# A change to a kernel

A Trainium2 kernel in raw Bass. Each change is traced through the code before it is run; then its result is given, and at the end why.

## The inputs

From the reference program:

~~~python
kernel_name = 'mk_adj_ffn_d1_adj_r2_e188a3'
~~~

The reference program's inputs, by name, type and shape:

~~~text
x: float32 [3327, 128]
adj: float32 [3327, 3327]
L0_gnn_gat_W: float32 [3, 128, 128]
L0_gnn_gat_a: float32 [3, 256, 1]
L0_gnn_edge_Wih: float32 [384, 128]
L0_gnn_edge_Whh: float32 [384, 128]
L0_gnn_edge_bih: float32 [384]
L0_gnn_edge_bhh: float32 [384]
L0_gnn_node_Wih: float32 [384, 128]
L0_gnn_node_Whh: float32 [384, 128]
L0_gnn_node_bih: float32 [384]
L0_gnn_node_bhh: float32 [384]
L0_ffn_gamma: float32 [128]
L0_ffn_beta: float32 [128]
L0_ffn_Wr: float32 [128, 8]
L0_ffn_br: float32 [8]
L0_ffn_W1: float32 [8, 128, 256]
L0_ffn_b1: float32 [8, 256]
L0_ffn_W2: float32 [8, 256, 128]
L0_ffn_b2: float32 [8, 128]
~~~

## The kernel

This version passes the check below. Parts that the changes do not touch are left out, as marked.

~~~python
from contextlib import ExitStack
import concourse.bass as bass
from concourse import mybir
import numpy as np
N = 3327
H = 128
HEADS = 3
TILES = -(-N // 128)
NP = TILES * 128
CHUNK = 512
FIRST = NP % CHUNK
CHUNKS = [(0, FIRST)] + [(c, CHUNK) for c in range(FIRST, NP, CHUNK)]
# ... lines 13 to 25 left out
SETS = ((0, 1), (2, 3), (4,), (5,), (6,))
# ... lines 27 to 95 left out
def graph_layer_kernel(nc, x, x_t, adj_rows, adj_cols, diag, ident_in, sum_parts_in, level_at_in,
# ... lines 97 to 105 left out
    with ctx:
# ... lines 107 to 328 left out
        NCH = len(CHUNKS)
# ... lines 330 to 336 left out
        def due(c, ago):
            return LAST_OF.get(c - ago) if c >= ago else None
        BEYOND = len(CHUNKS) + 1
        POOLED = 6
        LAST_SET = len(SETS) - 1
        LAST_SORTED = LAST_SET - 1
        ROUTED_IN = [bank[4 + g - (LAST_SET - 1)] if g >= LAST_SET - 1 else bank[2] for g in range(len(SETS))]
# ... lines 344 to 524 left out
        def _(pool):
# ... lines 526 to 581 left out
            for c in range(BEYOND + 1):
                if c < POOLED:
                    edge_mixed(c)
                if due(c, 2) in range(LAST_SET):
                    to_experts(due(c, 2))
# ... lines 587 to 594 left out
        def _(act):
# ... lines 596 to 698 left out
            def exponentials_signed():
                for c, (c0, w) in enumerate(CHUNKS):
                    if c < len(k_in):
                        act.wait_ge(k_in[c], 16)
                    for first, end in ((0, SLOT), (SLOT, TILES)):
                        with act.Fori(0, end - first) as t:
                            act.wait_ge(g_y, t + (TILES * c + first + 1))
                            place = wexp[:, 0:2, :, 0:w].rearrange("p b i c -> p (b i) c")
                            nc.scalar.activation(place, place, ACT.Exp, scale=-1.0).then_inc(g_e, 1)
                        if c == 0 and first == 0:
                            keep_rows()
            def exponentials_plain():
                for c, (c0, w) in enumerate(CHUNKS):
                    def tile(t, k):
                        n = TILES * c
                        slot = (n + k) % SLOTS
                        place = wexp[:, slot, LAST, 0:w]
                        act.wait_ge(g_w, t + (n + 1))
                        nc.scalar.activation(place, row_of(c, LAST), ACT.Relu,
                                             bias=h[:, bass.ds(t, 1), H + SCORES + LAST]).then_inc(g_relu, 1)
                        act.wait_ge(g_y, t + (n + 1))
                        both = wexp[:, slot, 0:LAST, 0:w]
                        nc.scalar.activation(both, both, ACT.Exp, bias=shift[:, 0:1], scale=-1.0)
                        act.wait_ge(g_relu, t + (n + 1))
                        nc.scalar.activation(place, place, ACT.Exp, bias=shift[:, 0:1], scale=-1.0).then_inc(g_e, 1)
                    if c < len(k_in):
                        act.wait_ge(k_in[c], 16)
                    if c == 0:
                        tiles_by_four(act, 0, SLOT, tile)
                        keep_rows()
                        tiles_by_four(act, SLOT, TILES, tile)
                    else:
                        tiles_by_four(act, 0, TILES, tile)
            with act.If(signed > 0):
                keep_support(NCH - 1)
                scores_again()
                denominators_signed()
                keep_first_rows()
                exponentials_signed()
            with act.Else():
                keep_support(NCH - 1)
                level_sums_kept()
                exponentials_plain()
            load_table(ACT.Sigmoid)
            act.wait_ge(t_ready, 2)
            def edge_gates(c):
                w = CHUNKS[c][1]
                act.wait_ge(pe_cells, made(c, "gate"))
                if c >= 2:
                    act.wait_ge(dve_cells, celled(c - 2, "mixed"))
                nc.scalar.activation(temporary(c, 1), bank[6][:, 0:w], ACT.Sigmoid, bias=bias[:, 0, 0:1])
                nc.scalar.activation(temporary(c, 2), bank[3][:, 0:w], ACT.Sigmoid, bias=bias[:, 0, 1:2])\
                    .then_inc(act_cells, 1)
            def attention_kept(c):
                act.wait_ge(pe_cells, made(c, "heads"))
                if c >= 2:
                    act.wait_ge(pe_cells, made(c - 2, "node"))
                nc.scalar.activation(temporary(c, 0), bank[7][:, 0:CHUNKS[c][1]], ACT.Copy).then_inc(act_cells, 1)
            def node_gates(c):
                w = CHUNKS[c][1]
                act.wait_ge(pe_cells, made(c, "node"))
                nc.scalar.activation(temporary(c, 4), bank[6][:, 0:w], ACT.Sigmoid, bias=bias[:, 1, 0:1])
                nc.scalar.activation(temporary(c, 5), bank[3][:, 0:w], ACT.Sigmoid, bias=bias[:, 1, 1:2])\
                    .then_inc(act_cells, 1)
            def rows_normed(g):
                act.wait_ge(n_inverse, g + 1)
                for t in range(*OF_SET[g]):
                    last = nc.scalar.activation(
                        rows_out[:, t, :, 0:H], x_kept[:, t, :].unsqueeze(1).broadcast_to([128, 2, H]), ACT.Identity,
                        bias=stats[:, 5, t:t + 1], scale=stats[:, 1, t:t + 1])
                last.then_inc(n_normed, 1)
            def weigh(g):
                t0, t1 = OF_SET[g]
                act.wait_ge(l_gap, g + 1)
                nc.scalar.activation(rows_out[:, t0:t1, 0, H + 1], gap[:, 0:t1 - t0], ACT.Sigmoid)
                nc.scalar.activation(rows_out[:, t0:t1, 1, H + 1], gap[:, 0:t1 - t0], ACT.Sigmoid, scale=-1.0)\
                    .then_inc(l_weights, 1)
            for c in range(BEYOND + 1):
                if c < NCH:
                    edge_gates(c)
# ... lines 779 to 784 stand in the diff
                    nc.scalar.activation(temporary(c, 4), temporary(c, 4), ACT.Tanh).then_inc(act_cells, 1)
                if due(c, 2) == LAST_SET:
# ... lines 787 to 793 stand in the diff
            load_table(ACT.Gelu)
            def last_gelu(e):
                act.wait_ge(m_hid, e + 1)
                if e >= AHEAD + 2:
                    act.wait_ge(m_down, e - 1)
                for a in range(HALVES):
                    at = HID + HALVES * H + a
                    last = nc.scalar.activation(act_of(e)[:, a, :], bank[hidden_in(e) + a][:, 0:CHUNK], ACT.Gelu,
                                                bias=expert_of(e)[:, at:at + 1])
                last.then_inc(m_act, 1)
            for e in range(AHEAD):
                last_gelu(e)
            act.wait_ge(m_turned, GATE_SIDE)
            nc.scalar.activation(last_gates[0:PARTED, :], bank[5][0:PARTED, 0:CHUNK], ACT.Copy)
            nc.scalar.activation(last_bf[0:PARTED, :], bank[5][0:PARTED, 0:CHUNK], ACT.Copy).then_inc(m_input, 1)
            def batch_in(n):
                act.wait_ge(b_turned, n + 1)
                if n >= 3:
                    act.wait_ge(b_hid, n - 2)
                nc.scalar.activation(turned[:, n % 3, :], bank[n % 2][:, 0:BATCH], ACT.Identity, bias=beta_sb,
                                     scale=gamma_sb).then_inc(b_input, 1)
            def batch_gelu(n):
                act.wait_ge(b_hid, n + 1)
                if n >= 3:
                    act.wait_ge(b_down, n - 2)
                for a in range(HALVES):
                    last = nc.scalar.activation(act_h[:, n % 3, a, :], bank[2 + n % 2][:, a * BATCH:(a + 1) * BATCH], ACT.Gelu,
                                                bias=b1_of[a][:, n % NX, :])
                last.then_inc(b_act, 1)
            def batch_kept(n):
                act.wait_ge(b_down, n + 1)
                if n >= 2:
                    act.wait_ge(b_back, n - 1)
                nc.scalar.activation(y_t[:, n % 2, :], bank[4 + n % 2][:, 0:BATCH], ACT.Identity, bias=b2_of[:, n % NX, :])\
                    .then_inc(b_kept, 1)
            act.wait_ge(tables_ready, 1)
            for n in range(-3, BATCHES):
                if n + 3 < BATCHES:
                    batch_in(n + 3)
                if 0 <= n + 2 < BATCHES:
                    batch_gelu(n + 2)
                if 0 <= n + 1 < BATCHES:
                    batch_kept(n + 1)
            for e in range(AHEAD, E):
                last_gelu(e)
            act.wait_ge(m_down, E)
            nc.scalar.activation(last_feat, bank[5][:, 0:CHUNK], ACT.Copy).then_inc(m_input, 1)
        @block.vector
        def _(dve):
            order = InOrder(dve, dve_order)
            roots = []
            def normalise(source, out, done, wait_for):
                for q, tiles in GROUPS:
                    wait_for(q)
                    for t in tiles:
                        last = nc.vector.bn_stats(bn[:, t, :], source(t))
                order.done(last)
                mean, inv, value, spare, variance, again = (stats[:, k, :] for k in (2, 1, 0, 3, 4, 5))
                nc.vector.tensor_tensor(mean, bn[:, :, 1], bn[:, :, 4], ALU.add)
                order.done(nc.vector.tensor_tensor(variance, bn[:, :, 2], bn[:, :, 5], ALU.add))
                nc.vector.tensor_tensor(spare, bn[:, :, 1], bn[:, :, 4], ALU.subtract)
                order.done(nc.vector.tensor_scalar(variance, variance, 1.0 / H, None, ALU.mult))
                order.done(nc.vector.tensor_tensor(spare, spare, spare, ALU.mult))
                nc.vector.tensor_scalar(mean, mean, 0.5, None, ALU.mult)
                order.done(nc.vector.scalar_tensor_tensor(out=variance, in0=spare, scalar=0.25, in1=variance,
                                                          op0=ALU.mult, op1=ALU.add))
                def inverse_root():
                    nc.vector.tensor_scalar(value, variance, EPS, None, ALU.add).then_inc(var_ready, 1)
                    roots.append(1)
                    dve.wait_ge(root_ready, len(roots))
                    order.done(nc.vector.reciprocal(inv, inv))
                    order.done(nc.vector.tensor_tensor(spare, inv, inv, ALU.mult))
                    order.done(nc.vector.tensor_tensor(spare, spare, value, ALU.mult))
                    order.done(nc.vector.tensor_scalar(spare, spare, -0.5, 1.5, ALU.mult, ALU.add))
                    order.done(nc.vector.tensor_tensor(inv, inv, spare, ALU.mult))
                inverse_root()
                for q, tiles in GROUPS:
                    for t in tiles:
                        last = nc.vector.tensor_scalar(out[:, t, :], source(t), mean[:, t:t + 1], inv[:, t:t + 1],
                                                       ALU.subtract, ALU.mult)
# ... lines 874 to 1119 left out
            def products_plain():
# ... lines 1121 to 1139 left out
                for c in range(NCH):
                    for first, end, at in stretches(c):
# ... lines 1142 to 1144 left out
                        if end - first < SLOTS:
                            for t in range(first, end):
                                if t + 1 < TILES:
                                    distance(c, t + 1, t + 1)
                                elif c + 1 < NCH:
# ... lines 1150 to 1207 left out
            def deviations(g):
                t0, t1 = OF_SET[g]
                mean, inv, value, spare, variance, offset = (stats[:, k, t0:t1] for k in (2, 1, 0, 3, 4, 5))
                half = [bn[:, t0:t1, k] for k in range(6)]
                nc.vector.tensor_tensor(mean, half[1], half[4], ALU.add)
                nc.vector.tensor_tensor(variance, half[2], half[5], ALU.add)
                order.done(nc.vector.tensor_tensor(spare, half[1], half[4], ALU.subtract))
                nc.vector.tensor_scalar(variance, variance, 1.0 / H, None, ALU.mult)
                nc.vector.tensor_scalar(mean, mean, 0.5, None, ALU.mult)
                order.done(nc.vector.tensor_tensor(spare, spare, spare, ALU.mult))
                order.done(nc.vector.scalar_tensor_tensor(out=variance, in0=spare, scalar=0.25, in1=variance, op0=ALU.mult,
                                                        op1=ALU.add))
                order.done(nc.vector.tensor_scalar(value, variance, 1.0 + EPS, EPS * EPS, ALU.mult, ALU.add))
                order.done(nc.vector.tensor_copy(spare, value.bitcast(i32)))
                order.done(nc.vector.tensor_scalar(inv.bitcast(i32), spare, -0.5, ROOT_START, ALU.mult, ALU.add))
                for _ in range(ROOT_STEPS):
                    order.done(nc.vector.tensor_tensor(spare, inv, inv, ALU.mult))
                    order.done(nc.vector.scalar_tensor_tensor(out=spare, in0=spare, scalar=-0.5, in1=value, op0=ALU.mult,
                                                            op1=ALU.mult))
                    order.done(nc.vector.scalar_tensor_tensor(out=inv, in0=spare, scalar=1.5, in1=inv, op0=ALU.add,
                                                            op1=ALU.mult))
                nc.vector.scalar_tensor_tensor(out=offset, in0=mean, scalar=-1.0, in1=inv, op0=ALU.mult, op1=ALU.mult)\
                    .then_inc(n_inverse, 1)
# ... lines 1231 to 1233 left out
            def route(g):
                t0, t1 = OF_SET[g]
                nt = t1 - t0
                wide = [128, nt, E]
                codes = iota.unsqueeze(1).broadcast_to(wide)
                logit, rest, hot1, hot2, picked = (shaped(v, g) for v in (logit_f, rest_f, hot1_f, hot2_f, picked_f))
                def largest(values, best, hot):
                    order.done(nc.vector.tensor_reduce(best, values, AX.X, ALU.max))
                    order.done(nc.vector.tensor_tensor(picked, values, best.unsqueeze(2).broadcast_to(wide), ALU.is_equal))
                    order.done(nc.vector.tensor_tensor(picked, picked, codes, ALU.mult))
                    order.done(nc.vector.tensor_reduce(where[:, 0:nt], picked, AX.X, ALU.min))
                    order.done(nc.vector.tensor_tensor(hot, codes, where[:, 0:nt].unsqueeze(2).broadcast_to(wide),
                                                     ALU.is_equal))
                mixed = ROUTED_IN[g][:, 64:64 + nt * E].rearrange("p (t e) -> p t e", e=E)
                dve.wait_ge(l_raw, SETS[g][-1] + 1)
                if g == 0:
                    dve.wait_ge(own_in, 16)
                if g > 0:
                    dve.wait_ge(l_weights, g)
                order.done(nc.vector.tensor_tensor(logit, mixed, diag_of[:, t0:t1].unsqueeze(2).broadcast_to(wide), ALU.mult))
                order.done(nc.vector.tensor_tensor(logit, logit, own_logits[:, t0:t1, :], ALU.add))
                order.done(nc.vector.tensor_tensor(logit, logit, stats[:, 1, t0:t1].unsqueeze(2).broadcast_to(wide),
                                                   ALU.mult))
                order.done(nc.vector.tensor_tensor(logit, logit, br_bc.unsqueeze(1).broadcast_to(wide), ALU.add))
                largest(logit, first[:, 0:nt], hot1)
                order.done(nc.vector.scalar_tensor_tensor(out=rest, in0=hot1, scalar=LOWEST, in1=logit, op0=ALU.mult,
                                                        op1=ALU.add))
                largest(rest, second[:, 0:nt], hot2)
                nc.vector.tensor_tensor(gap[:, 0:nt], first[:, 0:nt], second[:, 0:nt], ALU.subtract).then_inc(l_gap, 1)
                if g == LAST_SET:
                    gates_of_last(g, hot1, hot2, picked, rest)
                    return
                hot = hot_bf[:, 0:nt, :]
                order.done(nc.vector.tensor_tensor(hot, hot1, hot2, ALU.add))
                if g == 0:
                    nc.vector.memset(scans[:, :, 0:8, :], 0.0)
                    nc.vector.memset(run[:, 0, :], 0.0)
                order.done(nc.vector.tensor_copy(scans[:, 0, 8:8 + nt, :], hot))
                b, step = 0, 1
                while step < nt:
                    order.done(nc.vector.tensor_tensor(scans[:, 1 - b, 8:8 + nt, :], scans[:, b, 8:8 + nt, :],
                                                     scans[:, b, 8 - step:8 - step + nt, :], ALU.add))
                    b, step = 1 - b, 2 * step
                nc.vector.tensor_tensor(run[:, (g + 1) % 2, :], run[:, g % 2, :], scans[:, b, 7 + nt, :], ALU.add)\
                    .then_inc(l_hot, 1)
            def gates_of_last(g, hot1, hot2, gates, more):
                t0, t1 = OF_SET[g]
                dve.wait_ge(l_weights, g + 1)
                for k, hot, out_k in ((0, hot1, gates), (1, hot2, more)):
                    order.done(nc.vector.tensor_tensor(
                        out_k, hot, rows_out[:, t0:t1, k, H + 1].unsqueeze(2).broadcast_to([128, t1 - t0, E]), ALU.mult))
                order.done(nc.vector.tensor_tensor(gates, gates, more, ALU.add))
                rounded = hot_bf[:, 0:t1 - t0, :]
                for q in range(SPLIT - 1):
                    order.done(nc.vector.tensor_copy(rounded, gates))
                    order.done(nc.vector.tensor_copy(gate_parts[:, :, q, :], rounded))
                    to = gate_parts[:, :, q + 1, :] if q == SPLIT - 2 else gates
                    last = nc.vector.tensor_tensor(to, gates, gate_parts[:, :, q, :], ALU.subtract)
                    if q < SPLIT - 2:
                        order.done(last)
                last.then_inc(m_gates, 1)
            def place(g):
                t0, t1 = OF_SET[g]
                nt = t1 - t0
                hot1, hot2, picked, rest = (shaped(v, g) for v in (hot1_f, hot2_f, picked_f, rest_f))
                dve.wait_ge(l_rank, g + 1)
                order.done(nc.vector.tensor_tensor(rest, ROUTED_IN[g][:, 128:128 + nt * E].rearrange("p (t e) -> p t e", e=E),
                                                 region.unsqueeze(1).broadcast_to([128, nt, E]), ALU.add))
                for k, hot in enumerate((hot1, hot2)):
                    order.done(nc.vector.tensor_tensor(picked, hot, rest, ALU.mult))
                    order.done(nc.vector.tensor_reduce(slot[:, t0:t1, k], picked, AX.X, ALU.add))
                nc.vector.tensor_copy(slot_at[:, t0:t1, :], slot[:, t0:t1, :]).then_inc(l_slots, 1)
            def batch_tables():
                but_last = [128, BATCHES, E - 1]
                passed, product = (v.rearrange("p (b e) -> p b e", e=E - 1) for v in (passed_f, product_f))
                def over_batches(value):
                    return value.unsqueeze(1).broadcast_to(but_last)
                order.done(nc.vector.tensor_copy(n_expert, ROUTED_IN[LAST_SORTED][:, 400:400 + E]))
                order.done(nc.vector.tensor_scalar(n_expert, n_expert, 1.0 / BATCH, 0.5 - 0.5 / BATCH, ALU.mult, ALU.add))
                order.done(nc.vector.tensor_scalar(ends_a[:, E:2 * E], n_expert, ROUND, ROUND, ALU.add, ALU.subtract))
                nc.vector.tensor_scalar(step_f, ends_a[:, E:2 * E], -float(BATCH), float(NP), ALU.mult, ALU.add)
                now, then = ends_a, ends_b
                for step in (1, 2, 4):
                    order.done(nc.vector.tensor_tensor(then[:, E:2 * E], now[:, E:2 * E], now[:, E - step:2 * E - step], ALU.add))
                    now, then = then, now
                order.done(nc.vector.tensor_tensor(passed, batch_at.unsqueeze(2).broadcast_to(but_last),
                                                   over_batches(now[:, E:2 * E - 1]), ALU.is_ge))
                nc.vector.tensor_reduce(b_expert, passed, AX.X, ALU.add)
                order.done(nc.vector.tensor_tensor(product, passed, over_batches(step_f[:, 0:E - 1]), ALU.mult))
                order.done(nc.vector.tensor_reduce(b_row, product, AX.X, ALU.add))
                order.done(nc.vector.scalar_tensor_tensor(out=b_row, in0=batch_at, scalar=float(BATCH), in1=b_row, op0=ALU.mult,
                                                          op1=ALU.add))
                nc.vector.tensor_copy(expert_i, b_expert)
                nc.vector.tensor_scalar(row_i, b_row, float(E * NP), None, ALU.min).then_inc(tables_ready, 1)
            ROOT_START, ROOT_STEPS = 1597463007.0, 3
            dve.wait_ge(early_in, 16 * (EARLY_LOADS + 4))
            def centre_router():
                dve.wait_ge(l_sums, 1)
                nc.vector.scalar_tensor_tensor(out=router, in0=bank[1][:, 0:E], scalar=-1.0 / H, in1=router, op0=ALU.mult,
                                               op1=ALU.add)
                nc.vector.tensor_tensor(br_bc, br_bc, bank[1][:, E:2 * E], ALU.add).then_inc(l_router, 1)
# ... lines 1335 to 1341 stand in the diff
                    dve.wait_ge(pe_cells, made(c, "cand"))
                    candidate(c, 0, 1, bank[4], bank[5], dve_cells)
                    if c >= POOLED:
                        dve.wait_ge(act_cells, acted(c, "etanh"))
                        dve.wait_ge(n_turned, c - 1)
                        dve.wait_ge(l_raw, c - 1)
                        mix(c, 1)
                if c == 0:
                    centre_router()
                if c == 1:
                    dve.wait_ge(kept_in, 32)
                    nc.vector.memset(each_bf, 1.0)
                    nc.vector.memset(ends_a[:, 0:E], 0.0)
                    nc.vector.memset(ends_b[:, 0:E], 0.0)
                    order.done(nc.vector.tensor_reduce(
                        pick_from[0:PARTED, :], ident[0:PARTED, 0:PARTED].rearrange("p (q e) -> p e q", q=SPLIT), AX.X, ALU.add))
                    nc.vector.tensor_copy(pick, pick_from[0:PARTED, :].unsqueeze(2).broadcast_to([PARTED, E, 128]))
                    order.done(nc.vector.tensor_copy(upper_bf, upper))
                    dve.wait_ge(l_ids, 1)
                if 1 <= c < NCH:
                    nodes_kept(c - 1)
                if c == NCH:
                    nodes_kept(c - 1)
                if due(c, 2) in range(LAST_SET):
                    place(due(c, 2))
                if due(c, 2) == LAST_SORTED:
# ... lines 1368 to 1373 stand in the diff
                    dve.wait_ge(act_cells, acted(c, "ntanh"))
# ... lines 1375 to 1382 stand in the diff
                    .then_inc(b_where, 1)
            def batch_y(n):
                dve.wait_ge(b_back, n + 1)
                if n >= NY:
                    dve.wait_ge(b_out[n % NY], 16 * SIDES * (n // NY))
                for k in range(SIDES):
                    last = nc.vector.tensor_scalar(y_sb[:, n % NY, k, :], bank[6 + n % 2][:, 128 * k:128 * (k + 1)],
                                                   batch[:, n % NX, k, H + 1:ROW], None, ALU.mult)
                last.then_inc(b_y, 1)
            for n in range(BATCHES):
                batch_where(n)
                batch_y(n)
            def last_scaled(e):
                dve.wait_ge(m_act, e + 1)
                dve.wait_ge(m_spread, e + 1)
                nc.vector.tensor_tensor(act_of(e), act_of(e),
                                        bank[4 + 2 * (e % 2)][:, 0:CHUNK].unsqueeze(1).broadcast_to([128, HALVES, CHUNK]),
                                        ALU.mult).then_inc(m_scaled, 1)
            def results_added(q):
                t0, t1 = PIECES[q]
                dve.wait_ge(c_in[q], 32)
                for k in range(2):
                    last = nc.vector.tensor_tensor(x_kept[:, t0:t1, :], x_kept[:, t0:t1, :], y_of[k][:, t0:t1, :], ALU.add)
                    if k == 0:
                        order.done(last)
                last.then_inc(c_out, 1)
            for e in range(E - 2):
                last_scaled(e)
            results_added(0)
            for e in range(E - 2, E):
                last_scaled(e)
            for q in range(1, len(PIECES)):
                results_added(q)
            dve.wait_ge(m_turned, Y_SIDE)
            of_last = x_kept[:, SORTED:TILES, :]
            nc.vector.tensor_tensor(of_last, of_last, bank[7][:, 0:CHUNK].rearrange("p (t f) -> p t f", f=H), ALU.add)\
                .then_inc(c_out, 1)
        @block.tensor
        def _(pe):
            pe.wait_ge(consts, 4)
            pe.wait_ge(gatw_in, 16 * (3 + HEADS))
            for i in range(HEADS):
                last = nc.tensor.matmul(bank[2][:, 2 * i:2 * i + 2], gat_wt_sb[:, i, :], att_vec[:, i, :],
                                        start=True, stop=True)
            last.then_inc(att_psum, 1)
            pe.wait_ge(v_ready, 1)
            nc.tensor.matmul(bank[4][:, 0:UC], ones[:, :], w_att[:, :], start=True, stop=True).then_inc(att_psum, 1)
            pe.wait_ge(v_ready, 2)
            for t in range(TILES):
                if t % 12 == 0 and t < 24:
                    pe.wait_ge(xt_in[t // 12], 16)
                last = nc.tensor.matmul(bank[3][:, t * UC:(t + 1) * UC], h_t[:, t * 128:(t + 1) * 128],
                                        w_att[:, :], start=True, stop=True)
            last.then_inc(att_psum, 1)
            pe.wait_ge(ident_in_sem, 16)
            for q, tiles in GROUPS:
                pe.wait_ge(h_ready, q + 1)
                if q >= 2:
                    pe.wait_ge(ht_ready, q - 1)
                for t in tiles:
                    last = nc.tensor.transpose(bank[q % 2][:, t % 4 * 128:(t % 4 + 1) * 128], h[:, t, 0:H],
                                               ident[:, :])
                last.then_inc(ht_psum, 1)
            pe.wait_ge(small_in, 48)
            def add_scores(c):
                c0, w = CHUNKS[c]
                pe.wait_ge(a_kept, c + 1)
                if c >= 1:
                    pe.wait_ge(s_ready, c)
                nc.tensor.matmul(bank[4][0:32, 0:w], sum_parts[:, :], score_parts[:, 0:w], start=True,
                                 stop=True).then_inc(s_psum, 1)
            def turn_scores(c):
                c0, w = CHUNKS[c]
                pe.wait_ge(s_ready, c + 1)
                for t in range(c0 // 128, (c0 + w) // 128):
                    at = t * 128 - c0
                    last = nc.tensor.matmul(bank[7][:, t * SCORES:(t + 1) * SCORES], scores[:, c % 2, at:at + 128],
                                            ident[0:32, 1:1 + SCORES], start=True, stop=True)
                last.then_inc(c_psum, 1)
            def count_masks(c, g):
# ... lines 1463 to 1615 left out
                return nc.tensor.matmul(out[:, 0:w], whh[:, a * H:(a + 1) * H], h_t[:, c0:c0 + w], start=False, stop=True)
            def single(out, weight, inp, c):
                return nc.tensor.matmul(out[:, 0:CHUNKS[c][1]], weight[:, 2 * H:3 * H], inp, start=True, stop=True)
            def edge(c):
                c0, w = CHUNKS[c]
                here = support[:, c0:c0 + w]
                if c == 0:
                    pe.wait_ge(g_kept, HEADS * (NCH - 1))
                else:
                    pe.wait_ge(dve_cells, celled(c - 1, "edge"))
                single(bank[4], wih_e, here, c)
                single(bank[5], whh_e, h_t[:, c0:c0 + w], c).then_inc(pe_cells, 1)
                if c > 0:
                    pe.wait_ge(act_cells, acted(c - 1, "node"))
                both(bank[6], 0, 0, here, c)
                both(bank[3], 0, 1, here, c).then_inc(pe_cells, 1)
            def attend(c):
                c0, w = CHUNKS[c]
                if c == 0:
                    pe.wait_ge(g_kept, HEADS * NCH)
                else:
                    pe.wait_ge(dve_cells, celled(c - 1, "node"))
                for i in range(HEADS):
                    last = nc.tensor.matmul(bank[7][:, 0:w], gat_w_sb[:, i, :], heads[:, i, c0:c0 + w], start=i == 0,
                                            stop=i == HEADS - 1)
                last.then_inc(pe_cells, 1)
                single(bank[0], whh_n, h_t[:, c0:c0 + w], c)
            def node(c):
                attention = temporary(c, 0)
                pe.wait_ge(act_cells, acted(c, "att"))
                both(bank[6], 1, 0, attention, c)
                both(bank[3], 1, 1, attention, c)
                single(bank[7], wih_n, attention, c).then_inc(pe_cells, 1)
            def turn_nodes(c):
                c0, w = CHUNKS[c]
                pe.wait_ge(dve_cells, celled(c, "mixed"))
                pe.wait_ge(l_router, CENTRED)
                if c > 0:
                    pe.wait_ge(n_kept, c)
                for k in range(w // 128):
                    last = nc.tensor.transpose(bank[1][:, 128 * k:128 * (k + 1)],
                                               temporary(c, 3)[:, 128 * k:128 * (k + 1)], ident[:, :])
                last.then_inc(n_turned, 1)
            def sum_router():
                pe.wait_ge(l_router, SCALED)
                for k, terms in enumerate((router, shifted)):
                    last = nc.tensor.matmul(bank[1][:, E * k:E * (k + 1)], ones[:, :], terms, start=True, stop=True)
                last.then_inc(l_sums, 1)
            def raw_logits(c):
                c0, w = CHUNKS[c]
                g = [g for g, chunks in enumerate(SETS) if c in chunks][0]
                pe.wait_ge(dve_cells, celled(c, "mixed"))
                if c == 0:
                    pe.wait_ge(l_router, CENTRED)
                if g >= LAST_SET - 1:
                    pe.wait_ge(dve_cells, celled(NCH - 1, "edge"))
                elif c == SETS[g][0] and g > 0:
                    pe.wait_ge(l_slots, g)
                for t in range(w // 128):
                    at = 64 + E * (c0 // 128 + t - OF_SET[g][0])
                    last = nc.tensor.matmul(ROUTED_IN[g][:, at:at + E], temporary(c, 3)[:, 128 * t:128 * (t + 1)], router,
                                            start=True, stop=True)
                last.then_inc(l_raw, 1)
            def ranks(g):
                nt = OF_SET[g][1] - OF_SET[g][0]
                ranked = ROUTED_IN[g][:, 128:128 + nt * E]
                pe.wait_ge(l_hot, g + 1)
                nc.tensor.matmul(ranked, upper_bf, hot_bf[:, 0:nt, :].rearrange("p t e -> p (t e)"), start=True, stop=False)
                nc.tensor.matmul(ranked, each_bf, ahead(g).rearrange("p t e -> p (t e)"), start=False, stop=False)
                last = nc.tensor.matmul(ranked, each_bf, run[:, g % 2, :].unsqueeze(1).broadcast_to([128, nt, E]),
                                        start=False, stop=True)
                if g == LAST_SORTED:
                    last = nc.tensor.matmul(ROUTED_IN[g][:, 400:400 + E], each_bf, run[:, (g + 1) % 2, :], start=True, stop=True)
                last.then_inc(l_rank, 1)
            for c in range(BEYOND + 1):
                if c < NCH:
                    edge(c)
                if c < NCH:
                    attend(c)
                if c == 0:
# ... lines 1696 to 1707 stand in the diff
            last.then_inc(m_turned, 1)
            def last_hidden(e):
                if e >= AHEAD + 2:
                    pe.wait_ge(m_act, e - 1)
                for a in range(HALVES):
                    last = nc.tensor.matmul(bank[hidden_in(e) + a][:, 0:CHUNK], expert_of(e)[:, a * 128:(a + 1) * 128],
                                            last_feat, start=True, stop=True)
                last.then_inc(m_hid, 1)
            pe.wait_ge(m_in, 48)
            pe.wait_ge(m_input, X_SIDE)
            for e in range(AHEAD):
                last_hidden(e)
            pe.wait_ge(m_gates, 1)
            for k in range(TILES - SORTED):
                last = nc.tensor.transpose(bank[5][0:PARTED, 128 * k:128 * (k + 1)],
                                           gate_parts[:, k, :, :].rearrange("p q e -> p (q e)"), ident[:, :])
            last.then_inc(m_turned, 1)
            pe.wait_ge(m_act, 1)
            def batch_turned(n):
                pe.wait_ge(b_in[n % NX], 32 * (n // NX + 1))
                if n >= 2:
                    pe.wait_ge(b_input, n - 1)
                for k in range(SIDES):
                    last = nc.tensor.transpose(bank[n % 2][:, 128 * k:128 * (k + 1)], batch[:, n % NX, k, 0:H], ident[:, :])
                last.then_inc(b_turned, 1)
            def batch_hidden(n):
                pe.wait_ge(b_input, n + 1)
                if n >= 2:
                    pe.wait_ge(b_act, n - 1)
                for a in range(HALVES):
                    last = nc.tensor.matmul(bank[2 + n % 2][:, a * BATCH:(a + 1) * BATCH],
                                            w1_of[a][:, n % NX, :], turned[:, n % 3, :],
                                            start=True, stop=True)
                last.then_inc(b_hid, 1)
            def batch_down(n):
                pe.wait_ge(b_act, n + 1)
                if n >= 2:
                    pe.wait_ge(b_kept, n - 1)
                for a in range(HALVES):
                    last = nc.tensor.matmul(bank[4 + n % 2][:, 0:BATCH], w2_of[a][:, n % NX, :], act_h[:, n % 3, a, :],
                                            start=a == 0, stop=a == HALVES - 1)
                last.then_inc(b_down, 1)
            def batch_back(n):
                pe.wait_ge(b_kept, n + 1)
                if n >= 2:
                    pe.wait_ge(b_y, n - 1)
                for k in range(SIDES):
                    last = nc.tensor.transpose(bank[6 + n % 2][:, 128 * k:128 * (k + 1)], y_t[:, n % 2, 128 * k:128 * (k + 1)],
                                               ident[:, :])
                last.then_inc(b_back, 1)
            for n in range(-3, BATCHES):
                if n + 3 < BATCHES:
                    batch_turned(n + 3)
                if 0 <= n + 2 < BATCHES:
                    batch_hidden(n + 2)
                if 0 <= n + 1 < BATCHES:
                    batch_down(n + 1)
                if n >= 0:
                    batch_back(n)
            def last_spread(e):
                if e >= 2:
                    pe.wait_ge(m_scaled, e - 1)
                nc.tensor.matmul(bank[4 + 2 * (e % 2)][:, 0:CHUNK], pick[:, e, :], last_bf[0:PARTED, :], start=True,
                                 stop=True).then_inc(m_spread, 1)
            def last_down(e):
                pe.wait_ge(m_scaled, e + 1)
                for a in range(HALVES):
                    at = HID + a * H
                    last = nc.tensor.matmul(bank[5][:, 0:CHUNK], expert_of(e)[:, at:at + H], act_of(e)[:, a, :],
                                            start=False, stop=e == E - 1 and a == HALVES - 1)
                last.then_inc(m_down, 1)
            pe.wait_ge(m_input, GATE_SIDE)
            last_spread(0)
            pe.wait_ge(b_y, BATCHES)
            last_spread(1)
            nc.tensor.matmul(bank[5][:, 0:CHUNK], b2_rows[0:PARTED, :], last_gates[0:PARTED, :], start=True, stop=False)
            for e in range(E):
                if e + AHEAD < E:
                    last_hidden(e + AHEAD)
                last_down(e)
# ... lines 1788 to 1834 left out
~~~

## The check

Each version is built for the chip and then run in the instruction-level simulator with its race detector on. The run must end, and the outputs must be finite and agree with the reference within bounds. A version can fail by a data race, a semaphore race, a deadlock, NaN or inf, wrong values, a read of memory that it has not written, or a refusal by the build. The simulator fills memory that was never written with NaN and refuses most reads of bytes that still belong to an earlier tile.

## Change 1, to the kernel above

~~~diff
--- before.py
+++ after.py
@@ -779,6 +779,8 @@
                     attention_kept(c)
                     act.wait_ge(dve_cells, celled(c, "edge"))
                     nc.scalar.activation(temporary(c, 1), temporary(c, 1), ACT.Tanh).then_inc(act_cells, 1)
+                if due(c, 2) in range(LAST_SORTED):
+                    weigh(due(c, 2))
                 if c < NCH:
                     node_gates(c)
                     act.wait_ge(dve_cells, celled(c, "node"))
@@ -787,7 +789,7 @@
                     act.wait_ge(m_turned, X_SIDE)
                     nc.scalar.activation(last_feat, bank[4][:, 0:CHUNK], ACT.Identity, bias=beta_sb, scale=gamma_sb)\
                         .then_inc(m_input, 1)
-                if due(c, 2) is not None:
+                if due(c, 2) in range(LAST_SORTED, LAST_SET + 1):
                     weigh(due(c, 2))
                 if due(c, 1) is not None:
                     rows_normed(due(c, 1))
@@ -1335,7 +1337,7 @@
             nc.vector.tensor_scalar(router, wr_sb, gamma_sb, None, ALU.mult)
             nc.vector.tensor_scalar(shifted, wr_sb, beta_sb, None, ALU.mult).then_inc(l_router, 1)
             for c in range(BEYOND + 1):
-                if due(c, 2) is not None:
+                if due(c, 2) is not None and due(c, 2) != LAST_SORTED:
                     route(due(c, 2))
                 if c < NCH:
                     dve.wait_ge(act_cells, acted(c, "edge"))
@@ -1368,6 +1370,9 @@
                     batch_tables()
                 if due(c, 1) is not None and c != NCH - 1:
                     deviations(due(c, 1))
+                if due(c, 1) == LAST_SORTED:
+                    deviations(LAST_SORTED)
+                    route(LAST_SORTED)
                 if c < NCH:
                     dve.wait_ge(act_cells, acted(c, "node"))
                     candidate(c, 1, 4, bank[7], bank[0], dve_cells)
@@ -1375,8 +1380,6 @@
                     mix(c, 4)
                     dve.wait_ge(pool_edge, min(c + 1, POOLED))
                     nc.vector.tensor_tensor(temporary(c, 3), temporary(c, 3), temporary(c, 6), ALU.add).then_inc(dve_cells, 1)
-                if c == NCH - 1:
-                    deviations(due(c, 1))
             def batch_where(n):
                 dve.wait_ge(b_in[n % NX], 32 * (n // NX + 1))
                 nc.vector.tensor_tensor(where_i[:, n, :], batch[:, n % NX, :, H], spare_at[:, n, :], ALU.max)\
@@ -1696,12 +1699,14 @@
                     sum_router()
                 if 1 <= c <= NCH:
                     turn_nodes(c - 1)
-                if due(c, 2) in range(LAST_SET):
+                if 1 <= c <= NCH:
+                    raw_logits(c - 1)
+                if due(c, 2) in range(LAST_SORTED):
                     ranks(due(c, 2))
                 if c < NCH:
                     node(c)
-                if 1 <= c <= NCH:
-                    raw_logits(c - 1)
+                if due(c, 1) == LAST_SORTED:
+                    ranks(LAST_SORTED)
             pe.wait_ge(n_normed, LAST_SET + 1)
             for k, t in enumerate(range(SORTED, TILES)):
                 last = nc.tensor.transpose(bank[4][:, 128 * k:128 * (k + 1)], rows_out[:, t, 0, 0:H], ident[:, :])
~~~

### Trace

1. The hunks, in order.
 - ACT, after the edge tanh: `weigh(due(c, 2))` is added for sets in `range(LAST_SORTED)`. It waits `l_gap`, reads `gap`, writes `rows_out` column H+1 and increments `l_weights`.
 - ACT, late: the old `weigh` is narrowed to sets LAST_SORTED and LAST_SET.
 - DVE, top of the loop: `route` skips LAST_SORTED.
 - DVE, middle: `deviations(LAST_SORTED)` and `route(LAST_SORTED)` are added before the node candidate. They touch `stats`, `ROUTED_IN[3]`, `l_raw`, `l_weights`, `l_gap`, `l_hot` and `n_inverse`.
 - DVE, end: the `c == NCH - 1` call to `deviations` is removed.
 - PE: `raw_logits(c - 1)` moves from after `node(c)` to before `ranks`. `ranks` is narrowed to sets below LAST_SORTED, and `ranks(LAST_SORTED)` is added after `node(c)`. These touch bank[2], bank[4], bank[5], `l_raw`, `l_rank`, `l_hot` and `l_slots`.

2. Constants. N = 3327 gives TILES = 26, NP = 3328 and FIRST = 3328 % 512 = 256, then six chunks of 512, so NCH = 7 and BEYOND = 8. `SETS = ((0, 1), (2, 3), (4,), (5,), (6,))` gives LAST_SET = 4 and LAST_SORTED = 3. The definition of `LAST_OF` is left out; its name and its use with sets as values give last chunk to set: 1→0, 3→1, 4→2, 5→3, 6→4. So `due(c, 2)` is 0, 1, 2, 3, 4 at c = 3, 5, 6, 7, 8, and `due(c, 1)` is 0, 1, 2, 3, 4 at c = 2, 4, 5, 6, 7. `ROUTED_IN` is bank[2] for sets 0 to 2, bank[4] for set 3 and bank[5] for set 4.

3. ACT `weigh`, early placement. Sets 0, 1, 2 run at c = 3, 5, 6; sets 3, 4 run late at c = 7, 8. Each set is weighed exactly once and in ascending order, so the waits on `l_weights` keep their meaning. Is `l_gap >= g + 1` reachable at the new place? `route(g)` stands at the top of the same DVE trip, ahead of the edge candidate whose completion ACT awaited just before through `celled(c, "edge")`. The gap subtraction precedes that on the DVE queue, so this wait adds no cycle.

4. DVE `deviations`. At c = 6 the condition `c != NCH - 1` is false, so the general call is skipped, and the new block calls `deviations(3)` once. At c = 7, `due(7, 1)` is 4 and the general call runs. Every set is still covered once. `nodes_kept(5)` stands earlier in the same trip, as it does for the other sets' calls.

5. DVE `route(3)` at c = 6. It waits `l_raw >= 6`, meaning `raw_logits(5)`, which PE issues in its trip c = 6 ahead of `node(6)`. It also waits `l_weights >= 3`, meaning `weigh(2)`, which ACT now issues at c = 6 ahead of `node_gates(6)`. Could `raw_logits(5)` be stuck on `celled(NCH - 1, "edge")`? The edge candidate of chunk 6 stands before `route(3)` on DVE, so that closes. Taken on its own, trip 6 of these three engines makes progress.

6. PE `ranks(3)` after `node(6)`. It waits `l_hot >= 4`, given by the last add of `route(3)`, after the DVE reads of bank[4] columns 64 onward. Bank[4] was last the edge candidate input of chunk 6, consumed before `raw_logits(5)` may write it. Does a PSUM collision remain? The waits on `l_hot` and on `l_rank` in `place` separate PE writes from DVE reads there, so none is found.

7. PE, the move of `raw_logits` before `ranks`. The new order in one trip is `turn_nodes(c - 1)`, `raw_logits(c - 1)`, `ranks(due(c, 2))`, `node(c)`. The old order was `ranks`, `node`, `raw_logits`. The waits inside `raw_logits` for g below 3 include:
`elif c == SETS[g][0] and g > 0: pe.wait_ge(l_slots, g)`.
This guards bank[2], which sets 0 to 2 share.
 - Trip c = 1: `raw_logits(0)`, g = 0, no such wait.
 - Trip c = 2: `raw_logits(1)`, g = 0, no such wait.
 - Trip c = 3: `raw_logits(2)`. Chunk 2 lies in set 1 and is `SETS[1][0]`, so PE waits `l_slots >= 1`.

8. Question: who raises `l_slots` to 1? The printed increment is the last line of `place`:
`nc.vector.tensor_copy(slot_at[:, t0:t1, :], slot[:, t0:t1, :]).then_inc(l_slots, 1)`.
`place(0)` runs on DVE at c = 3, and begins with `dve.wait_ge(l_rank, g + 1)`, that is `l_rank >= 1`. The printed increment of `l_rank` is `last.then_inc(l_rank, 1)` at the end of `ranks`. `ranks(0)` is called on PE when `due(c, 2) == 0`, which is c = 3, now after `raw_logits(2)`. No earlier trip calls it, since `due` gives None for c = 0, 1 and 2.

9. The cycle is therefore closed. PE is held in `raw_logits(2)` on `l_slots >= 1`; DVE is held in `place(0)` on `l_rank >= 1`; the instruction that gives it is behind PE's own wait. A wait on the PE queue holds back what follows it, and the Trainium skill's PSUM page describes matmuls as starting and completing in program order, its one reordering on this engine being the pull-ahead of weight loads; that lets no `ranks` matmul past the wait. In the old order `ranks(0)` came first in trip 3, so `place(0)` could finish before `raw_logits(2)` needed it.

10. Other occurrences: `raw_logits(4)` in trip c = 5 opens set 2 and waits `l_slots >= 2`, needing `ranks(1)`, which is also issued later in trip 5. It repeats the cycle, though trip 3 stops first. Sets 3 and 4 take the other branch and are free of it. Left-out lines could in principle raise `l_slots`, but the value 1 means set 0 placed, and only `place` is shown doing that.

11. Weighing. The ACT and DVE hunks hold together, and the moved set-3 work at c = 6 is ordered. The PE hunk makes a wait depend on a later instruction of the same queue, on every schedule, at c = 3, before any output of these sets can be compared. No race or wrong value precedes it in the trips traced. The forecast is a hang: PE on `l_slots`, DVE on `l_rank`, the rest behind them.

Verdict before the run: it deadlocks (chance of passing: 3 in 100).

### Result

The version deadlocked.

~~~text
DeadlockException: Deadlock detected!
simulate(): machine quiescent with 56 timeline(s) still parked — deadlock:
  core 0 I-10101: parked on SemWait { wait: SyncWait { sync_type: semaphore, id: 215, ant_name: Some("l_rank"), wait_mode: sem_ge_imm, wait_value: Some(1), wait_reg: None }, receive_overhead_ns: 7 }
  core 0 I-13666: parked on SemWait { wait: SyncWait { sync_type: semaphore, id: 216, ant_name: Some("l_slots"), wait_mode: sem_ge_imm, wait_value: Some(1), wait_reg: None }, receive_overhead_ns: 29 }
[cut]
~~~

## Trying a fix

Steps 7 to 9 found it. I-10101 waits `l_rank` for 1, which is `place(0)`; I-13666 waits `l_slots` for 1, which is `raw_logits(2)`. `ranks(due(c, 2))` must precede `raw_logits(c - 1)`, which also clears step 10's set 2.

~~~diff
--- before.py
+++ after.py
@@ -1700,8 +1700,8 @@
                 if 1 <= c <= NCH:
                     turn_nodes(c - 1)
+                if due(c, 2) in range(LAST_SORTED):
+                    ranks(due(c, 2))
                 if 1 <= c <= NCH:
                     raw_logits(c - 1)
-                if due(c, 2) in range(LAST_SORTED):
-                    ranks(due(c, 2))
                 if c < NCH:
                     node(c)
~~~

`ranks(0)` needs only `route(0)` at the top of DVE trip 3, so `place(0)` can finish and `raw_logits(2)` goes on; trip 5 is alike. `raw_logits(5)` still precedes `node(6)`, and `place(2)` frees `hot_bf` before `route(3)`. The new risk is PE holding `node(c)` until `place` ends, but `place` stands before the DVE node candidate. Left-out lines in `nodes_kept` or Pool could still hide a second fault. Chance of passing: 85 in 100.

The patched version passed the check.

The run confirms that with `ranks` ahead of `raw_logits` the loop ends and the outputs agree in the simulator; it was not run on a chip. The patch cures the fault and keeps the change's early calls. As in the change, and unlike the kernel before it, at c = 3 and 5 `node(c)` stands behind an `l_slots` wait, so behind `place`. Putting `ranks` before `turn_nodes` would likely do as well. The change's ACT and DVE hunks were not tested alone.

## Why change 1 failed

A wait holds back everything behind it on its queue, so what leads to its increment must not stand there. That is the code's own order of waits. Before the change, `ranks(0)` stood ahead of `raw_logits(2)` in the same trip and protected the same wait. A chip would likely hang too: the Trainium skill's debugging page lists unsatisfiable semaphore waits as a cause of hangs.

The trace in hindsight. Steps 7 to 9 decided it, and they hold. The first result settles the doubt in step 10 whether an unprinted line raises `l_slots`: none did so in time. Step 2 inferred `LAST_OF`, whose definition is left out; both runs fit it. The second instance that step 10 names, in trip 5, was not reached by the failing version. The patched version lacks it, since `ranks(1)` now precedes `raw_logits(4)`. That this version passed also fits steps 3 to 6, which found no fault in the other moves.

To carry over. When calls change their order on one engine's queue, list the waits inside them for each trip, branch by branch, and follow each to its increment: if a wait cannot be met without an instruction that stands behind it on the same queue, directly or through other engines, the kernel deadlocks.
